# A change to a kernel

A Trainium2 kernel in Tile for eight cores. Each change is traced through the code before it is run; then its result is given, and at the end why.

## The inputs

From the reference program:

~~~python
kernel_name = 'mk_prb_d1_jaxref_r4_d80e76'
~~~

The reference program's inputs, by name, type and shape, before any split over the cores:

~~~text
L0_attn_x: bfloat16 [8, 1024, 256]
L0_attn_Wq: bfloat16 [256, 512]
L0_attn_Wk: bfloat16 [256, 512]
L0_attn_Wv: bfloat16 [256, 256]
L0_attn_Wo: bfloat16 [256, 256]
L0_attn_lambda_q1: bfloat16 [16]
L0_attn_lambda_k1: bfloat16 [16]
L0_attn_lambda_q2: bfloat16 [16]
L0_attn_lambda_k2: bfloat16 [16]
L0_attn_gamma: bfloat16 [256]
L0_attn_beta: bfloat16 [256]
L0_ffn_q_node_w: bfloat16 [15, 256]
L0_ffn_q_node_b: bfloat16 [15]
L0_ffn_q_w1: bfloat16 [16, 256, 64]
L0_ffn_q_b1: bfloat16 [16, 64]
L0_ffn_q_w2: bfloat16 [16, 64, 256]
L0_ffn_q_b2: bfloat16 [16, 256]
L0_ffn_k_node_w: bfloat16 [15, 256]
L0_ffn_k_node_b: bfloat16 [15]
L0_ffn_k_w1: bfloat16 [16, 256, 64]
L0_ffn_k_b1: bfloat16 [16, 64]
L0_ffn_k_w2: bfloat16 [16, 64, 256]
L0_ffn_k_b2: bfloat16 [16, 256]
L0_ffn_v_node_w: bfloat16 [15, 256]
L0_ffn_v_node_b: bfloat16 [15]
L0_ffn_v_w1: bfloat16 [16, 256, 64]
L0_ffn_v_b1: bfloat16 [16, 64]
L0_ffn_v_w2: bfloat16 [16, 64, 256]
L0_ffn_v_b2: bfloat16 [16, 256]
~~~

## The kernel

This version passes the check below. Parts that the changes do not touch are left out, as marked.

~~~python
import math
from itertools import chain
import concourse.bass as bass
from concourse import mybir
from concourse.masks import make_identity
_SH = (("core_a", "core_b", "hbm"), None, None)
def input_shard_spec():
    return {"L0_attn_x": _SH}
BF = mybir.dt.bfloat16
F32 = mybir.dt.float32
OP = mybir.AluOpType
AF = mybir.ActivationFunctionType
AX = mybir.AxisListType
P = 128
BIG = float(2.0**100)
LAMBDA_INIT = 0.8 - 0.6 * math.exp(-0.3 * 11)
ATTN_SCALE = 0.25
SAFE = 68.0
CYCLE_PE_NS = 1500.0
def kernel(tc, ins, outs):
    nc = tc.nc
    from contextlib import ExitStack
    with ExitStack() as ctx:
        _body(ctx, tc, nc, ins, outs[0])
def _body(ctx, tc, nc, ins, out):
    V, S, G, T = nc.vector, nc.scalar, nc.gpsimd, nc.tensor
    const = ctx.enter_context(tc.sbuf_pool(name="const", bufs=1))
    hp = ctx.enter_context(tc.sbuf_pool(name="hid", bufs=1))
    wk = ctx.enter_context(tc.sbuf_pool(name="work", bufs=2))
    pp = ctx.enter_context(tc.sbuf_pool(name="probs", bufs=10))
    psS = ctx.enter_context(tc.psum_pool(name="psS", bufs=3))
    psF = ctx.enter_context(tc.psum_pool(name="psF", bufs=2))
    def A(k):
        t = ins["L0_" + k]
        return t[tuple(slice(None) for _ in t.shape)]
    xr = const.tile([P, 8, 256], BF, name="xr")
    xv = A("attn_x")[0].rearrange("(p t) d -> p t d", t=8)
    wq = hp.tile([P, 2, 512], BF, name="wq", offset=40960)
    wkk = hp.tile([P, 2, 512], BF, name="wkk", offset=43008)
# ... lines 40 to 43 left out
    ident = const.tile([P, P], BF, name="ident")
    make_identity(nc, ident[:])
    wv = const.tile([P, 2, 256], BF, name="wv")
    wo = const.tile([P, 2, 256], BF, name="wo")
    nc.sync.dma_start(out=wv[:], in_=A("attn_Wv").rearrange("(ko p) m -> p ko m", p=P))
    nodes = const.tile([45, 256], BF, name="nodes")
    nbB = const.tile([P, 45], BF, name="nbB")
    lamv = const.tile([P, 4, 16], BF, name="lamv")
    for f, p in enumerate("kvq"):
        nc.sync.dma_start(out=nodes[15 * f : 15 * f + 15, :], in_=A(f"ffn_{p}_node_w"))
        nc.sync.dma_start(out=nbB[:, 15 * f : 15 * f + 15], in_=A(f"ffn_{p}_node_b").partition_broadcast(P))
    for n, k in enumerate(("lambda_q1", "lambda_k1", "lambda_q2", "lambda_k2")):
        nc.sync.dma_start(out=lamv[:, n, :], in_=A("attn_" + k).partition_broadcast(P))
    w1, w2, b2x, lx = {}, {}, {}, {}
    for f, p in enumerate("kvq"):
        w1[f] = const.tile([P, 2, 16, 64], BF, name=f"w1{p}")
        b2x[f] = const.tile([96, 256], BF, name=f"b2x{p}")
        lx[f] = const.tile([96, 1024], BF, name=f"lx{p}")
        G.memset(b2x[f][:], 0.0)
        G.memset(lx[f][:], 0.0)
        for ko in range(2):
            nc.sync.dma_start(
                out=w1[f][:, ko, :, :],
                in_=A(f"ffn_{p}_w1")[:, ko * P : (ko + 1) * P, :].rearrange("l p h -> p l h"),
            )
        if f == 1:
            w2[f] = const.tile([P, 8, 256], BF, name=f"w2{p}")
            nc.sync.dma_start(
                out=w2[f][:], in_=A(f"ffn_{p}_w2").rearrange("l h d -> (l h) d").rearrange("(m p) d -> p m d", p=P)
            )
        for r in range(2):
            nc.sync.dma_start(out=b2x[f][32 * f + 16 * r : 32 * f + 16 * r + 16, :], in_=A(f"ffn_{p}_b2"))
    gam = const.tile([P, 256], BF, name="gam")
    bet = const.tile([P, 256], BF, name="bet")
    nc.sync.dma_start(out=wo[:], in_=A("attn_Wo").rearrange("(ko p) m -> p ko m", p=P))
    nc.sync.dma_start(out=gam[:], in_=A("attn_gamma").partition_broadcast(P))
    nc.sync.dma_start(out=bet[:], in_=A("attn_beta").partition_broadcast(P))
    ones = const.tile([P, P], BF, name="ones")
    G.memset(ones[:], 1.0)
    I32 = mybir.dt.int32
    evn = const.tile([P, 2], F32, name="evn")
    id4 = ident[:].rearrange("p (j c) -> p j c", c=32)
    for s in range(2):
        V.tensor_reduce(out=evn[:, s : s + 1], in_=id4[:, :, 16 * s : 16 * s + 16], axis=AX.XY, op=OP.add)
    def rsqrt(out_, var, n, tag):
        v = wk.tile([P, n], F32, name=f"rv{tag}")
        w = wk.tile([P, n], F32, name=f"rw{tag}")
        V.tensor_scalar(out=v[:], in0=var, scalar1=1e-5, scalar2=None, op0=OP.add)
        V.tensor_scalar(out=out_.bitcast(I32), in0=v[:].bitcast(I32), scalar1=1, scalar2=None, op0=OP.logical_shift_right)
        V.tensor_scalar(out=out_.bitcast(I32), in0=out_.bitcast(I32), scalar1=-1.0, scalar2=1597463007.0, op0=OP.mult, op1=OP.add)
        for _ in range(3):
            V.scalar_tensor_tensor(out=w[:], in0=out_, scalar=-0.5, in1=out_, op0=OP.mult, op1=OP.mult)
            V.tensor_tensor(out=w[:], in0=w[:], in1=v[:], op=OP.mult)
            V.scalar_tensor_tensor(out=out_, in0=w[:], scalar=1.5, in1=out_, op0=OP.add, op1=OP.mult)
        return v
    def rsqrt1(out_, var):
        v = wk.tile([P, 1], F32, name="rv1")
        hv_ = wk.tile([P, 1], F32, name="rh1")
        w = wk.tile([P, 1], F32, name="rw1")
        V.tensor_scalar(out=v[:], in0=var, scalar1=1e-5, scalar2=None, op0=OP.add)
        V.tensor_scalar(out=hv_[:], in0=var, scalar1=1e-5, scalar2=-0.5, op0=OP.add, op1=OP.mult)
        V.tensor_scalar(out=out_.bitcast(I32), in0=v[:].bitcast(I32), scalar1=1, scalar2=None, op0=OP.logical_shift_right)
        V.tensor_scalar(out=out_.bitcast(I32), in0=out_.bitcast(I32), scalar1=-1.0, scalar2=1597463007.0, op0=OP.mult, op1=OP.add)
        for _ in range(3):
            V.scalar_tensor_tensor(out=w[:], in0=out_, scalar=hv_[:], in1=out_, op0=OP.mult, op1=OP.mult)
            V.scalar_tensor_tensor(out=out_, in0=w[:], scalar=1.5, in1=out_, op0=OP.add, op1=OP.mult)
    st = const.tile([P, 8, 6], F32, name="st")
    mv = const.tile([P, 8, 2], F32, name="mv")
    rstd = const.tile([P, 8], F32, name="rstd")
    std = const.tile([P, 8], F32, name="std")
    nmr = const.tile([P, 8], F32, name="nmr")
    xn = hp.tile([P, 8, 256], BF, name="xn", offset=32768)
    xT = const.tile([P, 2, 1024], BF, name="xT")
    xnT = const.tile([P, 2, 1024], BF, name="xnT")
    def ln_half(h):
        t4 = slice(4 * h, 4 * h + 4)
        for t in range(4 * h, 4 * h + 4):
            V.bn_stats(out=st[:, t, :], in_=xr[:, t, :])
        for t in range(4 * h, 4 * h + 4):
            V.bn_aggr(out=mv[:, t, :], in_=st[:, t, :])
        v = rsqrt(rstd[:, t4], mv[:, t4, 1], 4, "a")
        V.scalar_tensor_tensor(out=nmr[:, t4], in0=mv[:, t4, 0], scalar=-1.0, in1=rstd[:, t4], op0=OP.mult, op1=OP.mult)
        for t in range(4 * h, 4 * h + 4):
            if t % 2 == 0 and h == 0:
                S.activation(out=xn[:, t, :], in_=xr[:, t, :], func=AF.Identity, scale=rstd[:, t : t + 1], bias=nmr[:, t : t + 1])
            else:
                V.tensor_scalar(
                    out=xn[:, t, :], in0=xr[:, t, :], scalar1=mv[:, t, 0:1], scalar2=rstd[:, t : t + 1],
                    op0=OP.subtract, op1=OP.mult,
                )
        V.tensor_tensor(out=std[:, t4], in0=v[:], in1=rstd[:, t4], op=OP.mult)
    def tr_half(src, dst, h):
        ps = psF.tile([P, 2, 512], BF, name="F")
        for t in range(4):
            for ko in range(2):
                T.transpose(ps[:, ko, t * P : (t + 1) * P], src[:, 4 * h + t, ko * P : (ko + 1) * P], ident[:])
        V.tensor_copy(out=dst[:, :, h * 512 : (h + 1) * 512], in_=ps[:])
    QT = [const.tile([P, 4, 1024], BF, name=f"QT{s}") for s in range(2)]
    KT = const.tile([P, 4, 1024], BF, name="KT")
    Vx = const.tile([P, 8, 16, 17], BF, name="Vx")
    qm = const.tile([P, 4, 2], F32, name="qm")
    km = const.tile([P, 4], F32, name="km")
    def proj_mm(w, i, h):
        ps = psF.tile([P, 512], F32, name="F")
        for ko in range(2):
            T.matmul(ps[:], w[:, ko, i * P : (i + 1) * P], xnT[:, ko, h * 512 : (h + 1) * 512], start=ko == 0, stop=ko == 1)
        return ps
    def proj_k(i, h, eng=None):
        ps = proj_mm(wkk, i, h)
        dst = KT[:, i, h * 512 : (h + 1) * 512]
        if eng is S:
            S.activation(out=dst, in_=ps[:], func=AF.Copy)
        else:
            V.tensor_copy(out=dst, in_=ps[:])
    def proj_q0(h):
        ps = proj_mm(wq, 0, h)
        sl = slice(h * 512, (h + 1) * 512)
        V.tensor_scalar(out=QT[0][:, 0, sl], in0=ps[:], scalar1=evn[:, 0:1], scalar2=None, op0=OP.mult)
        if h == 0:
            S.activation(out=QT[1][:, 0, sl], in_=ps[:], func=AF.Copy, scale=evn[:, 1:2])
        else:
            V.tensor_scalar(out=QT[1][:, 0, sl], in0=ps[:], scalar1=evn[:, 1:2], scalar2=None, op0=OP.mult)
    def proj_q(i, h):
        ps = proj_mm(wq, i, h)
        sl = slice(h * 512, (h + 1) * 512)
        qu = wk.tile([P, 512], BF, name="qu")
        V.tensor_copy(out=qu[:], in_=ps[:])
        for s in range(2):
            G.tensor_scalar(out=QT[s][:, i, sl], in0=qu[:], scalar1=evn[:, s : s + 1], scalar2=1.0, op0=OP.mult, op1=OP.mult)
        V.tensor_reduce(out=qm[:, i, h : h + 1], in_=qu[:], axis=AX.X, op=OP.max, apply_absolute_value=True)
    def proj_bg(i, h):
        proj_k(i, h)
        yield 540
        proj_q(i, h)
        yield 540
    bad = const.tile([P, 1], F32, name="bad")
    badi = const.tile([P, 1], I32, name="badi")
    attn_fb = const.tile([P, 8, 256], BF, name="attn_fb")
    G.memset(attn_fb[:], 0.0)
    grp = const.tile([P, 8], F32, name="grp")
    def score_bound():
        V.tensor_reduce(out=grp[:], in_=ident[:].rearrange("p (g c) -> p g c", c=16), axis=AX.X, op=OP.add)
        for s in range(2):
            V.tensor_reduce(out=qm[:, 0, s : s + 1], in_=QT[s][:, 0, :], axis=AX.X, op=OP.max, apply_absolute_value=True)
            yield 50
        for i in range(4):
            V.tensor_reduce(out=km[:, i : i + 1], in_=KT[:, i, :], axis=AX.X, op=OP.max, apply_absolute_value=True)
            yield 50
        qx = wk.tile([P, 4], F32, name="qx", bufs=1)
        V.tensor_tensor(out=qx[:], in0=qm[:, :, 0], in1=qm[:, :, 1], op=OP.max)
        V.tensor_tensor(out=qx[:], in0=qx[:], in1=km[:], op=OP.mult)
        px = wk.tile([P, 4, 8], BF, name="px", bufs=1)
        V.tensor_tensor(
            out=px[:], in0=qx[:].unsqueeze(2).to_broadcast([P, 4, 8]), in1=grp[:].unsqueeze(1).to_broadcast([P, 4, 8]), op=OP.mult
        )
        yield 200
        ps = psF.tile([P, 512], F32, name="F")
        T.matmul(ps[:, 0:32], ones[:], px[:].rearrange("p a b -> p (a b)"), start=True, stop=True)
        V.tensor_reduce(out=bad[:], in_=ps[:, 0:32], axis=AX.X, op=OP.max)
        V.tensor_scalar(out=bad[:], in0=bad[:], scalar1=SAFE / ATTN_SCALE, scalar2=None, op0=OP.is_gt)
        V.tensor_copy(out=badi[:], in_=bad[:])
        yield 50
    def fallback():
        flag = nc.values_load(badi[0:1, 0:1], min_val=0, max_val=1)
        with tc.If(flag > 0):
            with tc.For_i(0, 8, hint_engines=()) as t, tc.For_i(0, 4, hint_engines=()) as i, tc.For_i(0, 4, hint_engines=()) as j:
                for s in range(2):
                    qh = wk.tile([P, P], BF, name="qh")
                    V.tensor_tensor(
                        out=qh[:], in0=QT[s][:, bass.ds(i, 1), bass.ds(t * P, P)].rearrange("p a b -> p (a b)"),
                        in1=grp[:, bass.ds(j * 2 + s, 1)].to_broadcast([P, P]), op=OP.mult,
                    )
                    m2 = wk.tile([P, 2], F32, name="fm2")
                    s2 = wk.tile([P, 2], F32, name="fs2")
                    nm = wk.tile([P, 1], F32, name="nm")
                    pf = wk.tile([P, 1024], BF, name="pf")
                    ssum = wk.tile([P, 1], F32, name="ssum")
                    for done in range(2):
                        for h in range(2):
                            sl = slice(h * 512, (h + 1) * 512)
                            ps = psF.tile([P, 512], F32, name="F")
                            T.matmul(ps[:], qh[:], KT[:, bass.ds(i, 1), sl].rearrange("p a b -> p (a b)"), start=True, stop=True)
                            if not done:
                                V.tensor_reduce(out=m2[:, h : h + 1], in_=ps[:], axis=AX.X, op=OP.max)
                            else:
                                S.activation(out=pf[:, sl], in_=ps[:], func=AF.Exp, bias=nm[:], scale=ATTN_SCALE, accum_out=s2[:, h : h + 1])
                        if not done:
                            V.tensor_tensor(out=nm[:], in0=m2[:, 0:1], in1=m2[:, 1:2], op=OP.max)
                            V.tensor_scalar(out=nm[:], in0=nm[:], scalar1=-ATTN_SCALE, scalar2=None, op0=OP.mult)
                    V.tensor_tensor(out=ssum[:], in0=s2[:, 0:1], in1=s2[:, 1:2], op=OP.add)
                    V.reciprocal(out=ssum[:], in_=ssum[:])
                    if s == 1:
                        V.tensor_tensor(out=ssum[:], in0=ssum[:], in1=lam[:], op=OP.mult)
                    pt = psF.tile([P, 8, P], BF, name="F")
                    for kt in range(8):
                        T.transpose(pt[:, kt, :], pf[:, kt * P : (kt + 1) * P], ident[:])
                    ptS = wk.tile([P, 8, P], BF, name="ptS")
                    V.tensor_copy(out=ptS[:], in_=pt[:])
                    po = psF.tile([P, 512], F32, name="F")
                    for kt in range(8):
                        T.matmul(
                            po[:, 0:16], ptS[:, kt, :], Vx[:, kt, bass.ds(i * 4 + j, 1), 0:16].rearrange("p a b -> p (a b)"),
                            start=kt == 0, stop=kt == 7,
                        )
                    of = wk.tile([P, 16], F32, name=f"of{s}")
                    V.tensor_scalar(out=of[:], in0=po[:, 0:16], scalar1=ssum[:], scalar2=None, op0=OP.mult)
                    if s == 0:
                        of0 = of
                V.tensor_tensor(
                    out=attn_fb[:, bass.ds(t, 1), bass.ds(i * 64 + j * 16, 16)],
                    in0=of0[:].unsqueeze(1), in1=of[:].unsqueeze(1), op=OP.subtract,
                )
    def guard(t0, n, c0, c1):
        V.copy_predicated(
            out=attn[:, t0 : t0 + n, c0:c1], mask=badi[:].unsqueeze(2).to_broadcast([P, n, c1 - c0]), data=attn_fb[:, t0 : t0 + n, c0:c1]
        )
    lam = const.tile([P, 1], F32, name="lam")
    ones3 = const.tile([P, 3, 96], BF, name="ones3")
    G.memset(ones3[:], 0.0)
    for f in range(3):
        G.memset(ones3[:, f, 32 * f : 32 * f + 32], 1.0)
    RB = const.tile([96, P], BF, name="RB")
    def small_consts():
        id3 = ident[0:96, 0:96].rearrange("p (f c) -> p f c", c=32)
        rbm = wk.tile([96, 1], F32, name="rbm", bufs=1)
        V.tensor_reduce(out=rbm[:], in_=id3[:, 0, 21:24], axis=AX.X, op=OP.add)
        V.tensor_scalar(out=RB[:], in0=ones[0:96, :], scalar1=rbm[:], scalar2=None, op0=OP.mult)
        lp = wk.tile([P, 2, 16], F32, name="lp", bufs=1)
        ls = wk.tile([P, 2], F32, name="ls", bufs=1)
        le = wk.tile([P, 2], F32, name="le", bufs=1)
        lv = lamv[:].rearrange("p (a b) d -> p a b d", b=2)
        V.tensor_tensor(out=lp[:], in0=lv[:, :, 0, :], in1=lv[:, :, 1, :], op=OP.mult)
        V.tensor_reduce(out=ls[:], in_=lp[:], axis=AX.X, op=OP.add)
        S.activation(out=le[:], in_=ls[:], func=AF.Exp)
        V.tensor_tensor(out=lam[:], in0=le[:, 0:1], in1=le[:, 1:2], op=OP.subtract)
        V.tensor_scalar(out=lam[:], in0=lam[:], scalar1=LAMBDA_INIT, scalar2=None, op0=OP.add)
    def proj_v(kt2):
        ps = psF.tile([P, 2, 256], F32, name="F")
        for a in range(2):
            kt = 2 * kt2 + a
            for ko in range(2):
                T.matmul(ps[:, a, :], xnT[:, ko, kt * P : (kt + 1) * P], wv[:, ko, :], start=(a == 0 and ko == 0), stop=ko == 1, skip_group_check=True)
        V.tensor_copy(
            out=Vx[:, 2 * kt2 : 2 * kt2 + 2, :, 0:16], in_=ps[:].rearrange("p a (h d) -> p a h d", d=16)
        )
        yield 550
    nwT = const.tile([P, 2, 45], BF, name="nwT")
    cN = const.tile([P, 45], F32, name="cN")
    E = hp.tile([P, 24, 32], BF, name="E", offset=16384)
    E2 = hp.tile([P, 24, 32], BF, name="E2", offset=18432)
    ET = const.tile([96, 1024], BF, name="ET")
    E2T = const.tile([96, 1024], BF, name="E2T")
    rb = const.tile([P, 1024], F32, name="rb")
    negm = const.tile([P, 8], F32, name="negm")
    pc = const.tile([P, 7, 8], BF, name="pc")
    tf = const.tile([P, 8], F32, name="tf")
    def pieces(src, dst_idx):
        cur = src
        for n, d in enumerate(dst_idx):
            V.tensor_copy(out=pc[:, d, :], in_=cur)
            if n + 1 < len(dst_idx):
                V.tensor_tensor(out=tf[:], in0=cur, in1=pc[:, d, :], op=OP.subtract)
                cur = tf[:]
    def prep_ffn():
        G.memset(E[:], 0.0)
        V.tensor_scalar(out=negm[:], in0=mv[:, :, 0], scalar1=-1.0, scalar2=None, op0=OP.mult)
        ps = psF.tile([P, 2, 512], BF, name="F")
        for ko in range(2):
            T.transpose(ps[:, ko, 0:45], nodes[:, ko * P : (ko + 1) * P], ident[0:45, 0:45])
        V.tensor_copy(out=nwT[:], in_=ps[:, :, 0:45])
        yield 300
        ps = psF.tile([P, 512], F32, name="F")
        for t in range(8):
            for ko in range(2):
                T.matmul(ps[:, t * 45 : (t + 1) * 45], xT[:, ko, t * P : (t + 1) * P], nwT[:, ko, :], start=(t == 0 and ko == 0), stop=ko == 1, skip_group_check=True)
        for ko in range(2):
            T.matmul(ps[:, 400:445], ones[:], nwT[:, ko, :], start=False, stop=ko == 1, skip_group_check=True)
        V.tensor_copy(out=cN[:], in_=ps[:, 400:445])
        s1 = hp.tile([P, 8, 45], F32, name="s1", offset=0)
        s2 = hp.tile([P, 8, 45], F32, name="s2", offset=2048)
        b8 = lambda a: a.unsqueeze(1).to_broadcast([P, 8, 45])
        b45 = lambda a: a.unsqueeze(2).to_broadcast([P, 8, 45])
        V.tensor_tensor(out=s1[:], in0=b8(nbB[:]), in1=b45(std[:]), op=OP.mult)
        V.tensor_tensor(out=s2[:], in0=b8(cN[:]), in1=b45(negm[:]), op=OP.mult)
        V.tensor_tensor(out=s1[:], in0=s1[:], in1=s2[:], op=OP.add)
        V.tensor_tensor(out=s2[:], in0=ps[:, 0:360].rearrange("p (t n) -> p t n", n=45), in1=s1[:], op=OP.add)
        bits = hp.tile([P, 24, 15], F32, name="bits", offset=4096)
        V.tensor_scalar(
            out=bits[:], in0=s2[:].rearrange("p t (f n) -> p (t f) n", n=15), scalar1=0.0, scalar2=None, op0=OP.is_ge
        )
        prev = None
        for lv_ in range(4):
            n = 1 << lv_
            cur = hp.tile([P, 24, n, 2], F32, name=f"pl{lv_}", offset=6144 + 2048 * lv_)
            bl = bits[:, :, n - 1 : 2 * n - 1]
            if prev is None:
                V.tensor_copy(out=cur[:, :, :, 1], in_=bl)
                V.tensor_scalar(out=cur[:, :, :, 0], in0=bl, scalar1=-1.0, scalar2=1.0, op0=OP.mult, op1=OP.add)
            else:
                pv = prev[:].rearrange("p g a b -> p g (a b)")
                V.tensor_tensor(out=cur[:, :, :, 1], in0=pv, in1=bl, op=OP.mult)
# ... lines 345 to 347 left out
        pieces(std[:], [0, 1])
        pieces(negm[:], [2, 3])
        pieces(rstd[:], [4, 5, 6])
        V.tensor_scalar(out=E[:, :, 0:16], in0=sel, scalar1=-1.0, scalar2=None, op0=OP.add)
        E4 = E[:].rearrange("p (t f) c -> p t f c", f=3)
        for col, d in ((16, 0), (17, 1), (18, 2), (19, 2), (20, 3), (21, 4), (22, 5), (23, 6)):
            V.tensor_copy(out=E4[:, :, :, col], in_=pc[:, d, :].unsqueeze(2).to_broadcast([P, 8, 3]))
        sel4 = sel.rearrange("p (t f) l -> p t (f l)", f=3)
# ... lines 356 to 365 left out
        for src, dst in ((E, ET), (E2, E2T)):
            ps = psF.tile([P, 1024], BF, name="F")
# ... lines 368 to 371 left out
        for h in range(2):
            ps = psF.tile([P, 512], F32, name="F")
# ... lines 374 to 376 left out
    chs = hp.tile([96, 1024], BF, name="chs", offset=36864)
    cls_ = hp.tile([96, 1024], BF, name="cls", offset=38912)
    def prep_lx():
# ... lines 380 to 390 left out
        for h in range(2):
            ps = psF.tile([P, 512], F32, name="F")
# ... lines 393 to 406 left out
    FR = mybir.dt.float32r
    hid, hv = [], []
    def alloc_hidden(f):
        if f == 1:
            hv.extend(hp.tile([P, 1024], BF, name=f"hv{m}", offset=2048 * m) for m in range(8))
        else:
            hid[:] = [hp.tile([P, 1024], FR, name=f"hid{f}{m}", offset=4096 * m) for m in range(8)]
    w2f = {}
    def w2_wide(f):
        w2f[f] = const.tile([P, 8, 256], FR, name="w2f")
        G.dma_start(
            out=w2f[f][:], in_=A("ffn_%s_w2" % "kvq"[f]).rearrange("l h d -> (l h) d").rearrange("(m p) d -> p m d", p=P)
        )
    def ffn_hidden(f):
        alloc_hidden(f)
        for m in range(8):
            if f == 2 and m == 3:
                yield "fallback"
            for h in range(2):
                sl = slice(h * 512, (h + 1) * 512)
                ps = psF.tile([P, 512], F32, name="F")
# ... lines 428 to 436 left out
    qk_hi = {f: [const.tile([P, 1024], BF, name=f"qk{f}h{d}") for d in range(2)] for f in (0, 2)}
    qk_lo = {f: [const.tile([P, 1024], BF, name=f"qk{f}l{d}") for d in range(2)] for f in (0, 2)}
    def ffn_out_t(f):
        for d in range(2):
            for h in range(2):
                sl = slice(h * 512, (h + 1) * 512)
                ps = psF.tile([P, 512], F32, name="F")
                T.matmul(ps[:], b2x[f][:, d * P : (d + 1) * P], E2T[:, sl], start=True, stop=False)
                for m in range(8):
                    T.matmul(ps[:], w2f[f][:, m, d * P : (d + 1) * P], hid[m][:, sl], start=False, stop=m == 7)
                    if m == 3:
                        yield 1150
                qf = wk.tile([P, 512], F32, name="hf", bufs=2)
                if f == 0:
                    V.scalar_tensor_tensor(out=qf[:], in0=ps[:], scalar=1.0 / 16.0, in1=rb[:, sl], op0=OP.mult, op1=OP.mult)
                else:
                    V.tensor_copy(out=qf[:], in_=ps[:])
                G.tensor_copy(out=qk_hi[f][d][:, sl], in_=qf[:])
                G.tensor_tensor(out=qk_lo[f][d][:, sl], in0=qf[:], in1=qk_hi[f][d][:, sl], op=OP.subtract)
                yield 1150
    vvb = []
    def ffn_out_v(f):
        vvb.append(hp.tile([P, 8, 256], BF, name="vv", offset=40960))
        vv = vvb[0]
        for kt in range(8):
            ps = psF.tile([P, 512], F32, name="F")
            ts_ = slice(kt * P, (kt + 1) * P)
            T.matmul(ps[:, 0:256], E2T[:, ts_], b2x[f][:], start=True, stop=False)
            for m in range(8):
                T.matmul(ps[:, 0:256], hv[m][:, ts_], w2[f][:, m, :], start=False, stop=m == 7)
            V.tensor_scalar(out=vv[:, kt, :], in0=ps[:, 0:256], scalar1=rstd[:, kt : kt + 1], scalar2=None, op0=OP.mult)
            yield 1200
    xb = const.tile([P, 8, 256], F32, name="xb")
    fa = {}
    def fa_scores(t, h):
        ts_ = slice(t * P, (t + 1) * P)
        sl = slice(h * 512, (h + 1) * 512)
        if h == 0:
            fa[t] = {"sc": hp.tile([P, 1024], F32, name=f"sc{t}", offset=16384 + 4096 * (t % 2)), "mx": wk.tile([P, 2], F32, name="mx")}
        ps = psF.tile([P, 512], F32, name="F")
        n = 0
        for a, b in ((qk_hi, qk_hi), (qk_hi, qk_lo), (qk_lo, qk_hi)):
            for d in range(2):
                T.matmul(ps[:], a[2][d][:, ts_], b[0][d][:, sl], start=n == 0, stop=n == 5)
                n += 1
        V.tensor_scalar(
            out=fa[t]["sc"][:, sl], in0=ps[:], scalar1=1.0, scalar2=None, op0=OP.mult, op1=OP.max, accum_out=fa[t]["mx"][:, h : h + 1]
        )
        if h == 1:
            nm = wk.tile([P, 1], F32, name="nm")
            V.tensor_tensor(out=nm[:], in0=fa[t]["mx"][:, 0:1], in1=fa[t]["mx"][:, 1:2], op=OP.max)
            V.scalar_tensor_tensor(out=nm[:], in0=nm[:], scalar=-1.0, in1=rstd[:, t : t + 1], op0=OP.mult, op1=OP.mult)
            pf = fa[t]["pf"] = wk.tile([P, 1024], BF, name="pf")
            ssum = fa[t]["ssum"] = wk.tile([P, 1], F32, name="fsum", bufs=4)
            S.activation(out=pf[:], in_=fa[t]["sc"][:], func=AF.Exp, bias=nm[:], scale=rstd[:, t : t + 1], accum_out=ssum[:])
        return 1600
    def fa_pt(t):
        pt = psF.tile([P, 8, P], BF, name="F")
        for kt in range(8):
            T.transpose(pt[:, kt, :], fa[t]["pf"][:, kt * P : (kt + 1) * P], ident[:])
        fa[t]["ptS"] = wk.tile([P, 8, P], BF, name="ptS")
        V.tensor_copy(out=fa[t]["ptS"][:], in_=pt[:])
        V.reciprocal(out=fa[t]["ssum"][:], in_=fa[t]["ssum"][:])
        return 550
    def fa_pv(t):
        po = psF.tile([P, 512], F32, name="F")
        for kt in range(8):
            T.matmul(po[:, 0:256], fa[t]["ptS"][:, kt, :], vvb[0][:, kt, :], start=kt == 0, stop=kt == 7)
        V.scalar_tensor_tensor(out=xb[:, t, :], in0=po[:, 0:256], scalar=fa[t]["ssum"][:], in1=xb[:, t, :], op0=OP.mult, op1=OP.add)
        ffn_done[0] = t + 1
        return 1080
    attn = hp.tile([P, 8, 256], BF, name="attn", offset=32768)
    keep = {}
    def qk(u, k0):
        q0, w, i, s = u
        g = 512 // w
        tiles = []
        pss = [psS.tile([P, 2, 512], F32, name="S") for _ in range(2)]
        for a in range(g):
            kt = k0 + a
            for j in range(4):
                r = slice(32 * j, 32 * j + 32)
                T.matmul(
                    pss[j // 2][:, j % 2, a * w : (a + 1) * w], KT[r, i, kt * P : (kt + 1) * P], QT[s][r, i, q0 : q0 + w],
                    start=True, stop=True,
                )
        for jp in range(2):
            pt = pp.tile([P, 2, 512], BF, name="P")
            S.activation(out=pt[:], in_=pss[jp][:], func=AF.Exp, scale=ATTN_SCALE)
            tiles.append(pt)
        return tiles
    def av_piece(u, k0, tiles, first, last):
        q0, w, i, s = u
        nq = w // P
        g = 512 // w
        if first:
            keep["ps"] = psF.tile([P, nq, 4, 17], F32, name="F")
        ps = keep["ps"]
        for a in range(g):
            for j in range(4):
                for qt in range(nq):
                    T.matmul(
                        ps[:, qt, j, :], tiles[j // 2][:, j % 2, a * w + qt * P : a * w + (qt + 1) * P], Vx[:, k0 + a, 4 * i + j, :],
                        start=first and a == 0 and j == 0 and qt == 0, stop=last and a == g - 1, skip_group_check=True,
                    )
        if not last:
            return
        ktend = k0 + g
        src = ps[:]
        if w == 512:
            if ktend == 4:
                keep["part"] = wk.tile([P, 4, 4, 17], F32, name="part")
                V.tensor_copy(out=keep["part"][:], in_=ps[:])
                return
            tot = wk.tile([P, 4, 4, 17], F32, name="tot", bufs=1)
            V.tensor_tensor(out=tot[:], in0=ps[:], in1=keep["part"][:], op=OP.add)
            src = tot[:]
        r = wk.tile([P, nq, 4], F32, name="rcp")
        V.reciprocal(out=r[:], in_=src[:, :, :, 16])
        if s == 1:
            V.tensor_scalar(out=r[:], in0=r[:], scalar1=lam[:], scalar2=None, op0=OP.mult)
        o = wk.tile([P, nq, 4, 16], F32, name=f"o{s}")
        V.tensor_tensor(out=o[:], in0=src[:, :, :, 0:16], in1=r[:].unsqueeze(3).to_broadcast([P, nq, 4, 16]), op=OP.mult)
        if s == 0:
            keep["o0"] = o
        else:
            t0 = q0 // P
            V.tensor_tensor(
                out=attn[:, t0 : t0 + nq, 64 * i : 64 * i + 64].rearrange("p t (h d) -> p t h d", d=16),
                in0=keep["o0"][:], in1=o[:], op=OP.subtract,
            )
            if q0 > 0:
                guard(t0, nq, 64 * i, 64 * i + 64)
    yt = {}
    def final(q0, w):
        t0, n = q0 // P, w // P
        y = yt[q0] = hp.tile([P, n, 256], BF, name=f"y{q0}", offset=36864 + 2 * 256 * t0)
        if q0 == 0:
            guard(0, n, 0, 256)
        aT = wk.tile([P, 2, n, P], BF, name="aT", bufs=1)
        ps = psF.tile([P, 2, n, P], BF, name="F")
# ... lines 578 to 580 left out
        V.tensor_copy(out=aT[:], in_=ps[:])
        yield 140 * n
        for qp in range(0, n, 2):
            m = min(2, n - qp)
            ps = psF.tile([P, 2, 256], F32, name="F")
            for a in range(m):
                for ko in range(2):
                    T.matmul(ps[:, a, :], aT[:, ko, qp + a, :], wo[:, ko, :], start=(a == 0 and ko == 0), stop=ko == 1, skip_group_check=True)
            s2 = wk.tile([P, 2, 6], F32, name="st2")
            m2 = wk.tile([P, 2, 2], F32, name="mv2")
            yn = wk.tile([P, 2, 256], F32, name="yn", bufs=1)
            for a in range(m):
                V.bn_stats(out=s2[:, a, :], in_=ps[:, a, :])
                V.bn_aggr(out=m2[:, a, :], in_=s2[:, a, :])
            for a in range(m):
                V.scalar_tensor_tensor(
                    out=yn[:, a, :], in0=ps[:, a, :], scalar=m2[:, a, 0:1], in1=gam[:], op0=OP.subtract, op1=OP.mult
                )
            yield 900 * m
            l2 = wk.tile([P, 2], F32, name="l2")
            if m == 1:
                rsqrt1(l2[:, 0:1], m2[:, 0, 1:2])
            else:
                rsqrt(l2[:], m2[:, :, 1], 2, "b")
            for a in range(m):
                V.scalar_tensor_tensor(
                    out=y[:, qp + a, :], in0=yn[:, a, :], scalar=l2[:, a : a + 1], in1=xb[:, t0 + qp + a, :], op0=OP.mult, op1=OP.add
                )
            yield 300 * m
    def send(q0, w):
        t0, n = q0 // P, w // P
        ev = hp.tile([P, 8, n * 256], BF, name=f"ev{q0}", offset=2048 * (t0 * 2 if t0 == 0 else {4: 0, 6: 4, 7: 6}[t0]))
        with tc.collective(replica_groups=[list(range(8))], shared_outs=[ev[:]], sems=1) as cc:
            (recv,) = cc.sems
            cc.remote_dma_broadcast_einops(
                ev[:], yt[q0][:].rearrange("p t d -> p (t d)"), remote_sem=recv, repeat="R p f -> S p R f"
            )
            cc.wait_inc(recv, 16, acquire=[ev[:]])
        ov = out[:, :, :].rearrange("r (p t) d -> p r t d", t=8)[:, :, t0 : t0 + n, :]
        last = t0 + n == 8
        for r in range(0, 8, 4):
            for t in range(n):
                eng = nc.scalar if last and r else nc.sync
                eng.dma_start(
                    out=ov[:, r : r + 4, t, :], in_=ev[:, r : r + 4, t * 256 : (t + 1) * 256]
                )
    def run(g):
        for _ in g:
            pass
    with tc.manual_schedule(engines={mybir.EngineType.PE}):
        ln_half(0)
        tr_half(xn, xnT, 0)
        proj_q0(0)
        proj_k(0, 0, S)
        ln_half(1)
        G.memset(Vx[:], 1.0)
        chunks = [(0, 512), (512, 256), (768, 128), (896, 128)]
        ffn_done = [0]
        def background():
            tr_half(xn, xnT, 1)
            yield 700
            yield from proj_v(0)
            proj_k(0, 1)
            yield 540
            for k in range(1, 4):
                yield from proj_v(k)
            small_consts()
            yield from proj_bg(1, 0)
            proj_k(1, 1)
            yield 540
            for h in range(2):
                tr_half(xr, xT, h)
                yield 700
            for t in range(8):
                G.tensor_tensor(out=xb[:, t, :], in0=xr[:, t, :], in1=bet[:], op=OP.add)
            yield from prep_ffn()
            yield from prep_lx()
            yield from proj_bg(2, 0)
            proj_k(2, 1)
            yield 540
            w2_wide(0)
            yield from ffn_hidden(0)
            yield from proj_bg(3, 0)
            proj_k(3, 1)
            yield 540
            proj_q0(1)
            yield 540
            for i in range(1, 4):
                proj_q(i, 1)
                yield 540
            yield from ffn_out_t(0)
            yield from score_bound()
            yield from ffn_hidden(2)
            yield from ffn_out_t(2)
            yield from ffn_hidden(1)
            yield from ffn_out_v(1)
            for t in range(10):
                if t < 8:
                    yield fa_scores(t, 0)
                if t >= 2:
                    yield fa_pv(t - 2)
                if t < 8:
                    yield fa_scores(t, 1)
                if 1 <= t <= 8:
                    yield fa_pt(t - 1)
                if t == 6:
                    yield from finish(chunks[0])
        def finish(ch):
            yield from final(*ch)
            send(*ch)
        work = []
        for q0, w in chunks:
            for i in range(4):
                for s in range(2):
                    for k0 in range(0, 8, 512 // w):
                        work.append(((q0, w, i, s), k0))
        bg = background()
        credit = 0.0
        spent = [0.0]
        pieces_q = []
        group = []
        after = []
        want = []
        def take(budget):
            used = 0.0
            while used < budget:
                d = next(bg, None)
                if d is None:
                    return used
                if d == "fallback":
                    want.append(d)
                    continue
                used += d
                spent[0] += d
            return used
        for c, (u, k0) in enumerate(work):
            q0, w, i, s = u
            tiles = qk(u, k0)
            if want and not pieces_q:
                want.clear()
                fallback()
                w2_wide(2)
            credit += CYCLE_PE_NS
            if pieces_q:
                credit -= take(min(credit, 500)) if credit > 0 else 0
                for _ in range(2):
                    if pieces_q:
                        av_piece(*pieces_q.pop(0))
                        credit -= 420
            credit -= take(credit) if credit > 0 else 0
            group.append((u, k0, tiles))
            g = 512 // w
            if k0 + g == 8 or (w == 512 and k0 == 3):
                for n, (uu, kk, tt) in enumerate(group):
                    pieces_q.append((uu, kk, tt, n == 0, n == len(group) - 1))
                group = []
            if i == 3 and s == 1 and k0 + g == 8 and q0 > 0:
                after.append((q0, w))
            elif after and not pieces_q and after[0][0] + after[0][1] <= ffn_done[0] * P and not (c % 2):
                bg = chain(finish(after.pop(0)), bg)
        print("bg total", spent[0], sum(1 for _ in bg))
        while pieces_q:
            av_piece(*pieces_q.pop(0))
        for ch in after:
            run(finish(ch))
~~~

## The check

Each version is built for the chip and then run in the instruction-level simulator with its race detector on. The run must end, and the outputs must be finite and agree with the reference within bounds. A version can fail by a data race, a semaphore race, a deadlock, NaN or inf, wrong values, a read of memory that it has not written, or a refusal by the build. The simulator fills memory that was never written with NaN and refuses most reads of bytes that still belong to an earlier tile. Tile gives a tile its slot at its first write; tiles of one tag take their slots in the order in which the code first writes them, while other ready work may be reordered; a deadlock over slots is found when the kernel is built.

## Change 1, to the kernel above

~~~diff
--- before.py
+++ after.py
@@ -16,7 +16,7 @@
 LAMBDA_INIT = 0.8 - 0.6 * math.exp(-0.3 * 11)
 ATTN_SCALE = 0.25
 SAFE = 68.0
-CYCLE_PE_NS = 1500.0
+CYCLE_PE_NS = 1480.0
 def kernel(tc, ins, outs):
     nc = tc.nc
     from contextlib import ExitStack
@@ -59,8 +59,6 @@
         w1[f] = const.tile([P, 2, 16, 64], BF, name=f"w1{p}")
         b2x[f] = const.tile([96, 256], BF, name=f"b2x{p}")
         lx[f] = const.tile([96, 1024], BF, name=f"lx{p}")
-        G.memset(b2x[f][:], 0.0)
-        G.memset(lx[f][:], 0.0)
         for ko in range(2):
             nc.sync.dma_start(
                 out=w1[f][:, ko, :, :],
@@ -71,8 +69,6 @@
             nc.sync.dma_start(
                 out=w2[f][:], in_=A(f"ffn_{p}_w2").rearrange("l h d -> (l h) d").rearrange("(m p) d -> p m d", p=P)
             )
-        for r in range(2):
-            nc.sync.dma_start(out=b2x[f][32 * f + 16 * r : 32 * f + 16 * r + 16, :], in_=A(f"ffn_{p}_b2"))
     gam = const.tile([P, 256], BF, name="gam")
     bet = const.tile([P, 256], BF, name="bet")
     nc.sync.dma_start(out=wo[:], in_=A("attn_Wo").rearrange("(ko p) m -> p ko m", p=P))
@@ -80,6 +76,8 @@
     nc.sync.dma_start(out=bet[:], in_=A("attn_beta").partition_broadcast(P))
     ones = const.tile([P, P], BF, name="ones")
     G.memset(ones[:], 1.0)
+    mhalf = const.tile([P, 8], F32, name="mhalf")
+    G.memset(mhalf[:], -0.5)
     I32 = mybir.dt.int32
     evn = const.tile([P, 2], F32, name="evn")
     id4 = ident[:].rearrange("p (j c) -> p j c", c=32)
@@ -87,26 +85,9 @@
         V.tensor_reduce(out=evn[:, s : s + 1], in_=id4[:, :, 16 * s : 16 * s + 16], axis=AX.XY, op=OP.add)
     def rsqrt(out_, var, n, tag):
         v = wk.tile([P, n], F32, name=f"rv{tag}")
-        w = wk.tile([P, n], F32, name=f"rw{tag}")
         V.tensor_scalar(out=v[:], in0=var, scalar1=1e-5, scalar2=None, op0=OP.add)
-        V.tensor_scalar(out=out_.bitcast(I32), in0=v[:].bitcast(I32), scalar1=1, scalar2=None, op0=OP.logical_shift_right)
-        V.tensor_scalar(out=out_.bitcast(I32), in0=out_.bitcast(I32), scalar1=-1.0, scalar2=1597463007.0, op0=OP.mult, op1=OP.add)
-        for _ in range(3):
-            V.scalar_tensor_tensor(out=w[:], in0=out_, scalar=-0.5, in1=out_, op0=OP.mult, op1=OP.mult)
-            V.tensor_tensor(out=w[:], in0=w[:], in1=v[:], op=OP.mult)
-            V.scalar_tensor_tensor(out=out_, in0=w[:], scalar=1.5, in1=out_, op0=OP.add, op1=OP.mult)
+        G.tensor_tensor(out=out_, in0=v[:], in1=mhalf[:, 0:n], op=OP.pow)
         return v
-    def rsqrt1(out_, var):
-        v = wk.tile([P, 1], F32, name="rv1")
-        hv_ = wk.tile([P, 1], F32, name="rh1")
-        w = wk.tile([P, 1], F32, name="rw1")
-        V.tensor_scalar(out=v[:], in0=var, scalar1=1e-5, scalar2=None, op0=OP.add)
-        V.tensor_scalar(out=hv_[:], in0=var, scalar1=1e-5, scalar2=-0.5, op0=OP.add, op1=OP.mult)
-        V.tensor_scalar(out=out_.bitcast(I32), in0=v[:].bitcast(I32), scalar1=1, scalar2=None, op0=OP.logical_shift_right)
-        V.tensor_scalar(out=out_.bitcast(I32), in0=out_.bitcast(I32), scalar1=-1.0, scalar2=1597463007.0, op0=OP.mult, op1=OP.add)
-        for _ in range(3):
-            V.scalar_tensor_tensor(out=w[:], in0=out_, scalar=hv_[:], in1=out_, op0=OP.mult, op1=OP.mult)
-            V.scalar_tensor_tensor(out=out_, in0=w[:], scalar=1.5, in1=out_, op0=OP.add, op1=OP.mult)
     st = const.tile([P, 8, 6], F32, name="st")
     mv = const.tile([P, 8, 2], F32, name="mv")
     rstd = const.tile([P, 8], F32, name="rstd")
@@ -115,14 +96,19 @@
     xn = hp.tile([P, 8, 256], BF, name="xn", offset=32768)
     xT = const.tile([P, 2, 1024], BF, name="xT")
     xnT = const.tile([P, 2, 1024], BF, name="xnT")
-    def ln_half(h):
+    epsv = {}
+    def ln_stats(h, ts_):
+        for t in ts_:
+            V.bn_stats(out=st[:, t, :], in_=xr[:, t, :])
+        for t in ts_:
+            V.bn_aggr(out=mv[:, t, :], in_=st[:, t, :])
+        if ts_[-1] % 4 == 3:
+            t4 = slice(4 * h, 4 * h + 4)
+            epsv[h] = rsqrt(rstd[:, t4], mv[:, t4, 1], 4, "a")
+    def ln_apply(h):
         t4 = slice(4 * h, 4 * h + 4)
-        for t in range(4 * h, 4 * h + 4):
-            V.bn_stats(out=st[:, t, :], in_=xr[:, t, :])
-        for t in range(4 * h, 4 * h + 4):
-            V.bn_aggr(out=mv[:, t, :], in_=st[:, t, :])
-        v = rsqrt(rstd[:, t4], mv[:, t4, 1], 4, "a")
-        V.scalar_tensor_tensor(out=nmr[:, t4], in0=mv[:, t4, 0], scalar=-1.0, in1=rstd[:, t4], op0=OP.mult, op1=OP.mult)
+        if h == 0:
+            V.scalar_tensor_tensor(out=nmr[:, t4], in0=mv[:, t4, 0], scalar=-1.0, in1=rstd[:, t4], op0=OP.mult, op1=OP.mult)
         for t in range(4 * h, 4 * h + 4):
             if t % 2 == 0 and h == 0:
                 S.activation(out=xn[:, t, :], in_=xr[:, t, :], func=AF.Identity, scale=rstd[:, t : t + 1], bias=nmr[:, t : t + 1])
@@ -131,7 +117,9 @@
                     out=xn[:, t, :], in0=xr[:, t, :], scalar1=mv[:, t, 0:1], scalar2=rstd[:, t : t + 1],
                     op0=OP.subtract, op1=OP.mult,
                 )
-        V.tensor_tensor(out=std[:, t4], in0=v[:], in1=rstd[:, t4], op=OP.mult)
+    def ln_std(h):
+        t4 = slice(4 * h, 4 * h + 4)
+        V.tensor_tensor(out=std[:, t4], in0=epsv[h][:], in1=rstd[:, t4], op=OP.mult)
     def tr_half(src, dst, h):
         ps = psF.tile([P, 2, 512], BF, name="F")
         for t in range(4):
@@ -159,10 +147,7 @@
         ps = proj_mm(wq, 0, h)
         sl = slice(h * 512, (h + 1) * 512)
         V.tensor_scalar(out=QT[0][:, 0, sl], in0=ps[:], scalar1=evn[:, 0:1], scalar2=None, op0=OP.mult)
-        if h == 0:
-            S.activation(out=QT[1][:, 0, sl], in_=ps[:], func=AF.Copy, scale=evn[:, 1:2])
-        else:
-            V.tensor_scalar(out=QT[1][:, 0, sl], in0=ps[:], scalar1=evn[:, 1:2], scalar2=None, op0=OP.mult)
+        V.tensor_scalar(out=QT[1][:, 0, sl], in0=ps[:], scalar1=evn[:, 1:2], scalar2=None, op0=OP.mult)
     def proj_q(i, h):
         ps = proj_mm(wq, i, h)
         sl = slice(h * 512, (h + 1) * 512)
@@ -179,7 +164,6 @@
     bad = const.tile([P, 1], F32, name="bad")
     badi = const.tile([P, 1], I32, name="badi")
     attn_fb = const.tile([P, 8, 256], BF, name="attn_fb")
-    G.memset(attn_fb[:], 0.0)
     grp = const.tile([P, 8], F32, name="grp")
     def score_bound():
         V.tensor_reduce(out=grp[:], in_=ident[:].rearrange("p (g c) -> p g c", c=16), axis=AX.X, op=OP.add)
@@ -259,9 +243,6 @@
         )
     lam = const.tile([P, 1], F32, name="lam")
     ones3 = const.tile([P, 3, 96], BF, name="ones3")
-    G.memset(ones3[:], 0.0)
-    for f in range(3):
-        G.memset(ones3[:, f, 32 * f : 32 * f + 32], 1.0)
     RB = const.tile([96, P], BF, name="RB")
     def small_consts():
         id3 = ident[0:96, 0:96].rearrange("p (f c) -> p f c", c=32)
@@ -305,7 +286,6 @@
                 V.tensor_tensor(out=tf[:], in0=cur, in1=pc[:, d, :], op=OP.subtract)
                 cur = tf[:]
     def prep_ffn():
-        G.memset(E[:], 0.0)
         V.tensor_scalar(out=negm[:], in0=mv[:, :, 0], scalar1=-1.0, scalar2=None, op0=OP.mult)
         ps = psF.tile([P, 2, 512], BF, name="F")
         for ko in range(2):
@@ -319,6 +299,9 @@
         for ko in range(2):
             T.matmul(ps[:, 400:445], ones[:], nwT[:, ko, :], start=False, stop=ko == 1, skip_group_check=True)
         V.tensor_copy(out=cN[:], in_=ps[:, 400:445])
+        raw = hp.tile([P, 8, 45], F32, name="raw", offset=20480)
+        V.tensor_copy(out=raw[:], in_=ps[:, 0:360].rearrange("p (t n) -> p t n", n=45))
+        yield 900
         s1 = hp.tile([P, 8, 45], F32, name="s1", offset=0)
         s2 = hp.tile([P, 8, 45], F32, name="s2", offset=2048)
         b8 = lambda a: a.unsqueeze(1).to_broadcast([P, 8, 45])
@@ -326,13 +309,16 @@
         V.tensor_tensor(out=s1[:], in0=b8(nbB[:]), in1=b45(std[:]), op=OP.mult)
         V.tensor_tensor(out=s2[:], in0=b8(cN[:]), in1=b45(negm[:]), op=OP.mult)
         V.tensor_tensor(out=s1[:], in0=s1[:], in1=s2[:], op=OP.add)
-        V.tensor_tensor(out=s2[:], in0=ps[:, 0:360].rearrange("p (t n) -> p t n", n=45), in1=s1[:], op=OP.add)
+        V.tensor_tensor(out=s2[:], in0=raw[:], in1=s1[:], op=OP.add)
         bits = hp.tile([P, 24, 15], F32, name="bits", offset=4096)
         V.tensor_scalar(
             out=bits[:], in0=s2[:].rearrange("p t (f n) -> p (t f) n", n=15), scalar1=0.0, scalar2=None, op0=OP.is_ge
         )
+        yield 700
         prev = None
         for lv_ in range(4):
+            if lv_ == 3:
+                yield 700
             n = 1 << lv_
             cur = hp.tile([P, 24, n, 2], F32, name=f"pl{lv_}", offset=6144 + 2048 * lv_)
             bl = bits[:, :, n - 1 : 2 * n - 1]
@@ -345,6 +331,7 @@
                 V.tensor_tensor(out=cur[:, :, :, 0], in0=pv, in1=cur[:, :, :, 1], op=OP.subtract)
             prev = cur
         sel = prev[:].rearrange("p g a b -> p g (a b)")
+        yield 700
         pieces(std[:], [0, 1])
         pieces(negm[:], [2, 3])
         pieces(rstd[:], [4, 5, 6])
@@ -352,6 +339,7 @@
         E4 = E[:].rearrange("p (t f) c -> p t f c", f=3)
         for col, d in ((16, 0), (17, 1), (18, 2), (19, 2), (20, 3), (21, 4), (22, 5), (23, 6)):
             V.tensor_copy(out=E4[:, :, :, col], in_=pc[:, d, :].unsqueeze(2).to_broadcast([P, 8, 3]))
+        yield 700
         sel4 = sel.rearrange("p (t f) l -> p t (f l)", f=3)
         E24 = E2[:].rearrange("p (t f) c -> p t f c", f=3)
         for r in range(2):
@@ -444,8 +432,8 @@
                 T.matmul(ps[:], b2x[f][:, d * P : (d + 1) * P], E2T[:, sl], start=True, stop=False)
                 for m in range(8):
                     T.matmul(ps[:], w2f[f][:, m, d * P : (d + 1) * P], hid[m][:, sl], start=False, stop=m == 7)
-                    if m == 3:
-                        yield 1150
+                    if m in (1, 4):
+                        yield 800
                 qf = wk.tile([P, 512], F32, name="hf", bufs=2)
                 if f == 0:
                     V.scalar_tensor_tensor(out=qf[:], in0=ps[:], scalar=1.0 / 16.0, in1=rb[:, sl], op0=OP.mult, op1=OP.mult)
@@ -453,7 +441,7 @@
                     V.tensor_copy(out=qf[:], in_=ps[:])
                 G.tensor_copy(out=qk_hi[f][d][:, sl], in_=qf[:])
                 G.tensor_tensor(out=qk_lo[f][d][:, sl], in0=qf[:], in1=qk_hi[f][d][:, sl], op=OP.subtract)
-                yield 1150
+                yield 800
     vvb = []
     def ffn_out_v(f):
         vvb.append(hp.tile([P, 8, 256], BF, name="vv", offset=40960))
@@ -479,6 +467,8 @@
             for d in range(2):
                 T.matmul(ps[:], a[2][d][:, ts_], b[0][d][:, sl], start=n == 0, stop=n == 5)
                 n += 1
+                if n == 3:
+                    yield 800
         V.tensor_scalar(
             out=fa[t]["sc"][:, sl], in0=ps[:], scalar1=1.0, scalar2=None, op0=OP.mult, op1=OP.max, accum_out=fa[t]["mx"][:, h : h + 1]
         )
@@ -489,7 +479,7 @@
             pf = fa[t]["pf"] = wk.tile([P, 1024], BF, name="pf")
             ssum = fa[t]["ssum"] = wk.tile([P, 1], F32, name="fsum", bufs=4)
             S.activation(out=pf[:], in_=fa[t]["sc"][:], func=AF.Exp, bias=nm[:], scale=rstd[:, t : t + 1], accum_out=ssum[:])
-        return 1600
+        yield 800
     def fa_pt(t):
         pt = psF.tile([P, 8, P], BF, name="F")
         for kt in range(8):
@@ -592,16 +582,13 @@
             for a in range(m):
                 V.bn_stats(out=s2[:, a, :], in_=ps[:, a, :])
                 V.bn_aggr(out=m2[:, a, :], in_=s2[:, a, :])
+            l2 = wk.tile([P, 2], F32, name="l2")
+            rsqrt(l2[:, 0:m], m2[:, 0:m, 1], m, f"b{m}")
             for a in range(m):
                 V.scalar_tensor_tensor(
                     out=yn[:, a, :], in0=ps[:, a, :], scalar=m2[:, a, 0:1], in1=gam[:], op0=OP.subtract, op1=OP.mult
                 )
-            yield 900 * m
-            l2 = wk.tile([P, 2], F32, name="l2")
-            if m == 1:
-                rsqrt1(l2[:, 0:1], m2[:, 0, 1:2])
-            else:
-                rsqrt(l2[:], m2[:, :, 1], 2, "b")
+            yield 600 * m
             for a in range(m):
                 V.scalar_tensor_tensor(
                     out=y[:, qp + a, :], in0=yn[:, a, :], scalar=l2[:, a : a + 1], in1=xb[:, t0 + qp + a, :], op0=OP.mult, op1=OP.add
@@ -627,16 +614,36 @@
     def run(g):
         for _ in g:
             pass
-    with tc.manual_schedule(engines={mybir.EngineType.PE}):
-        ln_half(0)
+    def pool_init():
+        G.memset(Vx[:, :, :, 16:17], 1.0)
+        G.memset(E[:], 0.0)
+        G.memset(ones3[:], 0.0)
+        for f in range(3):
+            G.memset(ones3[:, f, 32 * f : 32 * f + 32], 1.0)
+        for f, p in enumerate("kvq"):
+            G.memset(lx[f][:], 0.0)
+            G.memset(b2x[f][:], 0.0)
+            for r in range(2):
+                nc.sync.dma_start(out=b2x[f][32 * f + 16 * r : 32 * f + 16 * r + 16, :], in_=A(f"ffn_{p}_b2"))
+        G.memset(attn_fb[:], 0.0)
+    with tc.manual_schedule(engines={mybir.EngineType.PE, mybir.EngineType.DVE, mybir.EngineType.Pool}):
+        ln_stats(0, [0, 1, 2, 3])
+        V.bn_stats(out=st[:, 4, :], in_=xr[:, 4, :])
+        V.bn_stats(out=st[:, 5, :], in_=xr[:, 5, :])
+        ln_apply(0)
         tr_half(xn, xnT, 0)
+        proj_k(0, 0, S)
         proj_q0(0)
-        proj_k(0, 0, S)
-        ln_half(1)
-        G.memset(Vx[:], 1.0)
+        pool_init()
         chunks = [(0, 512), (512, 256), (768, 128), (896, 128)]
         ffn_done = [0]
         def background():
+            for t in (6, 7):
+                V.bn_stats(out=st[:, t, :], in_=xr[:, t, :])
+            ln_stats(1, [7])
+            for t in (4, 5, 6):
+                V.bn_aggr(out=mv[:, t, :], in_=st[:, t, :])
+            ln_apply(1)
             tr_half(xn, xnT, 1)
             yield 700
             yield from proj_v(0)
@@ -645,6 +652,8 @@
             for k in range(1, 4):
                 yield from proj_v(k)
             small_consts()
+            for h in range(2):
+                ln_std(h)
             yield from proj_bg(1, 0)
             proj_k(1, 1)
             yield 540
@@ -676,15 +685,13 @@
             yield from ffn_out_v(1)
             for t in range(10):
                 if t < 8:
-                    yield fa_scores(t, 0)
+                    yield from fa_scores(t, 0)
                 if t >= 2:
                     yield fa_pv(t - 2)
                 if t < 8:
-                    yield fa_scores(t, 1)
+                    yield from fa_scores(t, 1)
                 if 1 <= t <= 8:
                     yield fa_pt(t - 1)
-                if t == 6:
-                    yield from finish(chunks[0])
         def finish(ch):
             yield from final(*ch)
             send(*ch)
@@ -697,10 +704,9 @@
         bg = background()
         credit = 0.0
         spent = [0.0]
-        pieces_q = []
+        bursts = []
         group = []
         after = []
-        want = []
         def take(budget):
             used = 0.0
             while used < budget:
@@ -708,7 +714,8 @@
                 if d is None:
                     return used
                 if d == "fallback":
-                    want.append(d)
+                    fallback()
+                    w2_wide(2)
                     continue
                 used += d
                 spent[0] += d
@@ -716,30 +723,29 @@
         for c, (u, k0) in enumerate(work):
             q0, w, i, s = u
             tiles = qk(u, k0)
-            if want and not pieces_q:
-                want.clear()
-                fallback()
-                w2_wide(2)
             credit += CYCLE_PE_NS
-            if pieces_q:
-                credit -= take(min(credit, 500)) if credit > 0 else 0
-                for _ in range(2):
-                    if pieces_q:
-                        av_piece(*pieces_q.pop(0))
-                        credit -= 420
-            credit -= take(credit) if credit > 0 else 0
+            burst = bursts[0] if bursts and bursts[0][0] <= c else None
+            if burst:
+                bursts.pop(0)
+                for n, (uu, kk, tt) in enumerate(burst[1]):
+                    av_piece(uu, kk, tt, n == 0, n == len(burst[1]) - 1)
+                    credit -= 420
+                uu, kk, _ = burst[1][-1]
+                if uu[2] == 3 and uu[3] == 1 and kk + 512 // uu[1] == 8:
+                    after.append((uu[0], uu[1]))
+            if credit > 0 and not (burst and len(burst[1]) > 2):
+                if after and after[0][0] + after[0][1] <= ffn_done[0] * P:
+                    bg = chain(finish(after.pop(0)), bg)
+                credit -= take(credit)
             group.append((u, k0, tiles))
             g = 512 // w
             if k0 + g == 8 or (w == 512 and k0 == 3):
-                for n, (uu, kk, tt) in enumerate(group):
-                    pieces_q.append((uu, kk, tt, n == 0, n == len(group) - 1))
+                bursts.append((c + 2, group))
                 group = []
-            if i == 3 and s == 1 and k0 + g == 8 and q0 > 0:
-                after.append((q0, w))
-            elif after and not pieces_q and after[0][0] + after[0][1] <= ffn_done[0] * P and not (c % 2):
-                bg = chain(finish(after.pop(0)), bg)
-        print("bg total", spent[0], sum(1 for _ in bg))
-        while pieces_q:
-            av_piece(*pieces_q.pop(0))
+        print("bg total", spent[0], "left", sum(d for d in bg))
+        for _, group in bursts:
+            for n, (uu, kk, tt) in enumerate(group):
+                av_piece(uu, kk, tt, n == 0, n == len(group) - 1)
+        after.append(chunks[-1])
         for ch in after:
             run(finish(ch))
~~~

### Trace

1. Hunks in order.
   - `CYCLE_PE_NS` becomes 1480.
   - The memsets of `b2x`, `lx`, `attn_fb`, `ones3` and `E`, and the `b2` DMAs, move to `pool_init`.
   - `mhalf` [128, 8] F32 is new and set to -0.5.
   - `rsqrt` becomes one add and a Pool `pow`; `rsqrt1` goes.
   - `ln_half` splits into `ln_stats`, `ln_apply` and `ln_std`, with `epsv` holding the tag `rva` tiles.
   - `proj_q0` writes both halves on the Vector engine.
   - `prep_ffn` gains `raw` at offset 20480 and more yields.
   - `ffn_out_t` yields at m = 1 and 4; `fa_scores` becomes a generator with a yield at n = 3.
   - `final` takes its rsqrt before the yield, under tags `rvb1` and `rvb2`.
   - The Vector and Pool engines join `manual_schedule`; the start and the head of `background` are rewritten.
   - `pieces_q` becomes `bursts`; `fallback` is called inside `take`; chunk 0 finishes through `after`.

2. Moved memsets. `pool_init()` runs before `bg = background()` is first advanced, so `ones3`, `lx`, `b2x`, `E` and `attn_fb` are set before any printed reader. The `b2` DMAs follow their memset of the same tile inside the loop, and Tile orders that write after write. `Vx[:, :, :, 16:17]` gets its ones there, and `proj_v` writes columns 0:16. All 17 columns have a writer.

3. Space. `mhalf` adds 32 bytes a partition, and a few wk tags go or change by bytes. `raw` is 8*45*4 = 1440 bytes, at 20480 to 21920 of `hid`. `E` ends at 17920, `E2` at 19968, and `pl3` starts at 12288 and ends at 13824. `raw` touches none of them. Later tiles there (`hid`, `sc`) are allocated after prep, and Tile waits for the release.

4. The pow. `G.tensor_tensor(out=out_, in0=v[:], in1=mhalf[:, 0:n], op=OP.pow)` has only SBUF operands: `v` in wk, `mhalf` in const, `out_` in `rstd` or `l2`. The rule that Pool has no PSUM access is kept. The Trainium skill does not say whether pow is offered there, so no refusal can be derived. In `final`, the PSUM data reaches Pool only through `m2`, an SBUF tile.

5. First half of the layer norm. `ln_stats(0, [0, 1, 2, 3])` writes `st` 0..3, then `mv` 0..3, then tests `ts_[-1] % 4 == 3`: 3 % 4 = 3, so `rsqrt(rstd[:, 0:4], mv[:, 0:4, 1], 4, "a")` runs. Every `mv` entry it reads has been aggregated. `ln_apply(0)` then forms `nmr` and `xn` 0..3. This half is complete.

6. Second half. Before `background`, `st` 4 and 5 are written by the two loose `V.bn_stats` lines. The generator's first lines write `st` 6 and 7. Next comes `ln_stats(1, [7])`: `st` 7 is written once more, then `V.bn_aggr(out=mv[:, 7, :], ...)`. The test is 7 % 4 = 3, true, so `epsv[1] = rsqrt(rstd[:, 4:8], mv[:, 4:8, 1], 4, "a")` runs at once. Only afterwards comes `for t in (4, 5, 6): V.bn_aggr(out=mv[:, t, :], in_=st[:, t, :])`.

7. Does any earlier line write `mv` 4, 5 or 6? The printed writers of `mv` are the `bn_aggr` in `ln_stats` (t = 0..3, and 7) and that late loop. There is no memset of `mv`; `mv = const.tile([P, 8, 2], F32, name="mv")` only names it. So the instruction `V.tensor_scalar(out=v[:], in0=var, scalar1=1e-5, ...)` reads four values a partition, of which three (t = 4, 5, 6) were never written.

8. Could scheduling repair the order? The read precedes the write in program order, so Tile records write after read and keeps the aggregates later. The Vector engine is also now in `manual_schedule`. Nothing puts the aggregates first.

9. Consequence if the run went on. The bytes hold NaN, so `rva` and `rstd[:, 4:7]` become NaN through the pow, and `ln_apply(1)` multiplies `xn` 4..6 by it. `tr_half(xn, xnT, 1)` mixes that into K and V for every query.

10. Slots of tag `rva`. Two allocations exist (h = 0 and 1), bufs = 2, both live until `ln_std`. They fit.

11. P tiles. A full group of four holds 8, c = 4 brings 10, and c = 5 asks for 12 against bufs = 10. The activations of c = 5 wait for slots. Their psS writes need 2 of 3 banks, freed by the activations of c = 4, which have slots. The burst's matmuls at c = 5 follow on TensorE without needing those activations, and release 8 slots. No cycle.

12. PSUM tag `F`. `fa_scores` now keeps one slot over its yield with the accumulation half done. A burst opens and closes its own `ps` within one call, and `final` reads each `ps` before yielding, so at most two slots are needed together. Two live tiles occupy different banks, so a foreign `start` does not clear the open group's bits.

13. Overlays at the end. `ev0` spans 0 to 16384 over `hv`. Chunk 0 is finished only when `ffn_done[0]` is at least 4, hence after `ffn_out_v` has read every `hv`. `attn` (at `xn`'s offset) is first written after the burst at c = 17, long after the transposes of `xn`.

14. Whether `badi` is written before the first `guard` depends on background costs that include left-out lines (`ffn_hidden`, `prep_lx`), so nothing is concluded there.

15. Weighing. The one certain fault is in steps 6 and 7, and it arises on every schedule near the start of the run: an add that reads `mv` 4..6 ahead of their only writer. It shows as a never-written read, with NaN as its follow-on. The forecast is a failure by reading unwritten memory, with NaN as the next most likely label.

Verdict before the run: it reads memory that it has not written, or goes out of bounds (chance of passing: 3 in 100).

### Result

The version read memory that it had not written, or went out of bounds.

~~~text
concourse.bass_interp.WorkerFailure: Worker process crashed during simulation: 1 (exit code 1), 2 (exit code 1), 3 (exit code 1), 4 (exit code 1), 5 (exit code 1), 6 (exit code 1), 7 (exit code 1), 8 (exit code 1)
Worker 1 raised RuntimeError: Attempt to read data for sbuf tensor mv_170 (id: 31) accessed memory that's partially uninitialized
(The other workers' errors are in this exception's `raised`, and on stderr.)
~~~

## Trying a fix

Step 6 names the order and step 7 the missing writer. The message's partially uninitialized `mv_170` is `mv`: the add inside `rsqrt`, reached from `ln_stats(1, [7])`, reads entries 4 to 7, of which only 7 is aggregated. The aggregates of 4, 5 and 6 must come first.

~~~diff
--- before.py
+++ after.py
@@ -639,9 +639,8 @@
         ffn_done = [0]
         def background():
-            for t in (6, 7):
-                V.bn_stats(out=st[:, t, :], in_=xr[:, t, :])
-            ln_stats(1, [7])
+            V.bn_stats(out=st[:, 6, :], in_=xr[:, 6, :])
             for t in (4, 5, 6):
                 V.bn_aggr(out=mv[:, t, :], in_=st[:, t, :])
+            ln_stats(1, [7])
             ln_apply(1)
             tr_half(xn, xnT, 1)
~~~

Entries 4, 5 and 6 of `mv` now have their writer before `ln_stats(1, [7])`, which still supplies statistics and aggregate 7 before the shared `rsqrt`. Only the duplicate statistics of 7 go; no tile or byte is added. The remaining risk is a fault the early stop hid: `badi` reaching `guard` before `score_bound` under the new credits, or an ordering fault around the bursts. The printed costs make the first unlikely, so a pass is favoured. Chance of passing: 80 in 100.

The patched version passed the check.

The run confirms the reorder and shows no second fault in the simulator; the patched version was not run on a chip. It cures the fault and adds no order beyond what the data need. It gives up only the repeated statistics of entry 7. The test on the last index in `ln_stats` still leaves earlier entries to the caller. The forecast's view that `badi` comes in time rests partly on the left-out costs of `prep_lx` and `ffn_hidden`.

## Why change 1 failed

The deciding rule, that memory must be written before it is read, is the check's. Before the change `ln_half` kept it by itself: it aggregated `range(4 * h, 4 * h + 4)`, the same entries that its `rsqrt` then read.

By the code a chip would be harmed too (not run): `rstd` 4 to 6 would be computed from leftover SBUF bytes and would scale `xn` 4 to 6, which feed K and V.

The trace in hindsight. The forecast was right. Steps 6 and 7 decided it, and step 8 correctly ruled out rescue by scheduling.

Three steps are loose in a detail. Step 11 says the psS writes need "2 of 3 banks": these are slots, since a [P, 2, 512] F32 tile takes 4096 bytes a partition, two banks of 2 KiB, so the need is two of three slots, four of six banks. Step 13 says "`attn` (at `xn`'s offset) is first written after the burst at c = 17". For i = 0 and s = 1 the second-half group ends at c = 15 and is queued as `(c + 2, group)`, so the burst at c = 17 itself makes the first write. Step 12 says that a burst opens and closes its `ps` "within one call": `keep["ps"]` lives over all the `av_piece` calls of one burst, with no `take` between them. None of these details affects its step's conclusion.

Step 4 left open whether Pool offers pow; the patched version keeps that line and passed, so the build and the simulator accept it. Step 14 left the first `guard` open because of left-out lines; the patched version settles it.

To carry over. When a statistics routine is split so that part of a range is done early, list which entries are written at the moment its closing computation fires; a test on the last index does not show that the whole slice it reads has been filled.
